# First full version of the deformable-convolution plus mixture-of-experts block: one hand-synchronised program per engine, pipelined over 46 slots

A Trainium2 kernel in raw Bass, reviewed for correctness before it was run.

## The reference

~~~python
import numpy as np
import jax
import jax.numpy as jnp
def _softmax(x, axis=-1):
    return jax.nn.softmax(x, axis=axis)
def _gelu(x):
    return jax.nn.gelu(x, approximate=True)
def _silu(x):
    return jax.nn.silu(x)
def _sigmoid(x):
    return jax.nn.sigmoid(x)
def _layernorm(x, axis=-1, eps=1e-05):
    m = jnp.mean(x, axis=axis, keepdims=True)
    v = jnp.var(x, axis=axis, keepdims=True)
    return (x - m) / jnp.sqrt(v + eps)
def _scatter_add(tgt, idx, src, axis=0):
    return tgt.at[idx].add(src)
def _segment_sum(src, seg, n):
    return jax.ops.segment_sum(src, seg, n)
kernel_name = 'mk_metaformer_d1_conv_nchw256_r4_8d0fac'
def setup_inputs(seed: int=0):
    np.random.seed(seed)
    _w = jnp.asarray
    def _rec_inputs():
        import jax
        import jax.numpy as jnp
        _gk = jax.random.key(seed)
        x = -0.0002928 + 1 * jax.random.normal(jax.random.fold_in(_gk, 1), (4, 64, 16, 16), jnp.float32)
        return x
    x = _rec_inputs()
    def _L0_conv_setup():
        import jax, jax.numpy as jnp
        import numpy as np
        K_SIZE = 3
        STRIDE = 1
        DIL = 1
        PAD = (K_SIZE - 1) // 2 * DIL
        OFF_PAD = (K_SIZE - 1) // 2
        KK = K_SIZE * K_SIZE
        def _bilinear_sample(x, ys, xs):
            B, C, H, W = x.shape
            _, K, Ho, Wo = ys.shape
            y0 = jnp.floor(ys)
            x0 = jnp.floor(xs)
            y1, x1 = (y0 + 1.0, x0 + 1.0)
            wy1 = ys - y0
            wy0 = 1.0 - wy1
            wx1 = xs - x0
            wx0 = 1.0 - wx1
            x_flat = x.reshape(B, C, H * W)
            def gather_term(yi, xi, wt):
                valid = (yi >= 0) & (yi < H) & (xi >= 0) & (xi < W)
                yc = jnp.clip(yi, 0, H - 1).astype(jnp.int32)
                xc = jnp.clip(xi, 0, W - 1).astype(jnp.int32)
                idx = (yc * W + xc).reshape(B, -1)
                g = jax.vmap(lambda xf, i: xf[:, i])(x_flat, idx)
                w = (wt * valid.astype(wt.dtype)).reshape(B, 1, -1)
                return g * w
            out = gather_term(y0, x0, wy0 * wx0) + gather_term(y0, x1, wy0 * wx1) + gather_term(y1, x0, wy1 * wx0) + gather_term(y1, x1, wy1 * wx1)
            return out.reshape(B, C, K, Ho, Wo)
        def _dcn_v2(x, w_off, b_off, w_dcn):
            B, C, H, W = x.shape
            om = jax.lax.conv_general_dilated(x, w_off, (STRIDE, STRIDE), [(OFF_PAD, OFF_PAD)] * 2, dimension_numbers=('NCHW', 'OIHW', 'NCHW')) + b_off[None, :, None, None]
            offset = om[:, :2 * KK]
            mask = jax.nn.sigmoid(om[:, 2 * KK:])
            Ho, Wo = (offset.shape[2], offset.shape[3])
            off = offset.reshape(B, KK, 2, Ho, Wo)
            off_y, off_x = (off[:, :, 0], off[:, :, 1])
            kh = (jnp.arange(KK) // K_SIZE).astype(jnp.float32)
            kw = (jnp.arange(KK) % K_SIZE).astype(jnp.float32)
            py = (jnp.arange(Ho) * STRIDE - PAD).astype(jnp.float32)
            px = (jnp.arange(Wo) * STRIDE - PAD).astype(jnp.float32)
            ys = py[None, None, :, None] + (kh * DIL)[None, :, None, None] + off_y
            xs = px[None, None, None, :] + (kw * DIL)[None, :, None, None] + off_x
            sampled = _bilinear_sample(x, ys, xs)
            sampled = sampled * mask[:, None]
            w = w_dcn.reshape(w_dcn.shape[0], C, KK)
            return jnp.einsum('bckhw,ock->bohw', sampled, w)
        key = jax.random.key(seed)
        k1, k2, k3, k4 = jax.random.split(key, 4)
        B, C, H, W = (4, 64, 16, 16)
        O = 64
        x = jax.random.normal(k1, (B, C, H, W), jnp.float32)
        w_off = jax.random.normal(k2, (3 * KK, C, K_SIZE, K_SIZE), jnp.float32) * 0.01
        b_off = jax.random.normal(k3, (3 * KK,), jnp.float32) * 0.01
        w_dcn = jax.random.normal(k4, (O, C, K_SIZE, K_SIZE), jnp.float32) * (1.0 / np.sqrt(C * KK))
        return {'x': x, 'w_off': w_off, 'b_off': b_off, 'w_dcn': w_dcn}
    _L0_conv_all = _L0_conv_setup()
    _L0_conv_in = {k: v for k, v in _L0_conv_all.items() if k in ('w_off', 'b_off', 'w_dcn')}
    del _L0_conv_all
    def _L0_ffn_setup():
        import jax, jax.numpy as jnp
        import numpy as np
        TOP_K = 2
        key = jax.random.key(seed)
        ks = jax.random.split(key, 4)
        B, L, D, H, E = (8, 1024, 64, 256, 8)
        s = 0.02
        return {'x': jax.random.normal(ks[0], (B, L, D), jnp.float32), 'Wg': jax.random.normal(ks[1], (D, E), jnp.float32) * s, 'bg': jnp.zeros((E,), jnp.float32), 'W1': jax.random.normal(ks[2], (E, D, H), jnp.float32) * s, 'b1': jnp.zeros((E, H), jnp.float32), 'W2': jax.random.normal(ks[3], (E, H, D), jnp.float32) * s, 'b2': jnp.zeros((E, D), jnp.float32)}
    _L0_ffn_all = _L0_ffn_setup()
    _L0_ffn_in = {k: v for k, v in _L0_ffn_all.items() if k in ('Wg', 'bg', 'W1', 'b1', 'W2', 'b2')}
    del _L0_ffn_all
    return {'x': x, 'L0_conv_w_off': _L0_conv_in['w_off'], 'L0_conv_b_off': _L0_conv_in['b_off'], 'L0_conv_w_dcn': _L0_conv_in['w_dcn'], 'L0_ffn_Wg': _L0_ffn_in['Wg'], 'L0_ffn_bg': _L0_ffn_in['bg'], 'L0_ffn_W1': _L0_ffn_in['W1'], 'L0_ffn_b1': _L0_ffn_in['b1'], 'L0_ffn_W2': _L0_ffn_in['W2'], 'L0_ffn_b2': _L0_ffn_in['b2']}
def reference(x, L0_conv_w_off, L0_conv_b_off, L0_conv_w_dcn, L0_ffn_Wg, L0_ffn_bg, L0_ffn_W1, L0_ffn_b1, L0_ffn_W2, L0_ffn_b2):
    import jax
    import jax.numpy as jnp
    def _L0_conv_ref(x, w_off, b_off, w_dcn):
        import jax, jax.numpy as jnp
        import numpy as np
        K_SIZE = 3
        STRIDE = 1
        DIL = 1
        PAD = (K_SIZE - 1) // 2 * DIL
        OFF_PAD = (K_SIZE - 1) // 2
        KK = K_SIZE * K_SIZE
        def _bilinear_sample(x, ys, xs):
            B, C, H, W = x.shape
            _, K, Ho, Wo = ys.shape
            y0 = jnp.floor(ys)
            x0 = jnp.floor(xs)
            y1, x1 = (y0 + 1.0, x0 + 1.0)
            wy1 = ys - y0
            wy0 = 1.0 - wy1
            wx1 = xs - x0
            wx0 = 1.0 - wx1
            x_flat = x.reshape(B, C, H * W)
            def gather_term(yi, xi, wt):
                valid = (yi >= 0) & (yi < H) & (xi >= 0) & (xi < W)
                yc = jnp.clip(yi, 0, H - 1).astype(jnp.int32)
                xc = jnp.clip(xi, 0, W - 1).astype(jnp.int32)
                idx = (yc * W + xc).reshape(B, -1)
                g = jax.vmap(lambda xf, i: xf[:, i])(x_flat, idx)
                w = (wt * valid.astype(wt.dtype)).reshape(B, 1, -1)
                return g * w
            out = gather_term(y0, x0, wy0 * wx0) + gather_term(y0, x1, wy0 * wx1) + gather_term(y1, x0, wy1 * wx0) + gather_term(y1, x1, wy1 * wx1)
            return out.reshape(B, C, K, Ho, Wo)
        def _dcn_v2(x, w_off, b_off, w_dcn):
            B, C, H, W = x.shape
            om = jax.lax.conv_general_dilated(x, w_off, (STRIDE, STRIDE), [(OFF_PAD, OFF_PAD)] * 2, dimension_numbers=('NCHW', 'OIHW', 'NCHW')) + b_off[None, :, None, None]
            offset = om[:, :2 * KK]
            mask = jax.nn.sigmoid(om[:, 2 * KK:])
            Ho, Wo = (offset.shape[2], offset.shape[3])
            off = offset.reshape(B, KK, 2, Ho, Wo)
            off_y, off_x = (off[:, :, 0], off[:, :, 1])
            kh = (jnp.arange(KK) // K_SIZE).astype(jnp.float32)
            kw = (jnp.arange(KK) % K_SIZE).astype(jnp.float32)
            py = (jnp.arange(Ho) * STRIDE - PAD).astype(jnp.float32)
            px = (jnp.arange(Wo) * STRIDE - PAD).astype(jnp.float32)
            ys = py[None, None, :, None] + (kh * DIL)[None, :, None, None] + off_y
            xs = px[None, None, None, :] + (kw * DIL)[None, :, None, None] + off_x
            sampled = _bilinear_sample(x, ys, xs)
            sampled = sampled * mask[:, None]
            w = w_dcn.reshape(w_dcn.shape[0], C, KK)
            return jnp.einsum('bckhw,ock->bohw', sampled, w)
        return _dcn_v2(x, w_off, b_off, w_dcn)
    def _L0_ffn_ref(x, Wg, bg, W1, b1, W2, b2):
        import jax, jax.numpy as jnp
        import numpy as np
        TOP_K = 2
        B, L, D = x.shape
        E = W1.shape[0]
        xf = x.reshape(-1, D)
        gate_logits = xf @ Wg + bg
        top_w, top_i = jax.lax.top_k(gate_logits, TOP_K)
        top_w = jax.nn.softmax(top_w, axis=-1)
        w_dense = jnp.sum(jax.nn.one_hot(top_i, E, dtype=xf.dtype) * top_w[..., None], axis=1)
        out = jnp.zeros_like(xf)
        for e in range(E):
            h = jax.nn.gelu(xf @ W1[e] + b1[e], approximate=False)
            out = out + w_dense[:, e:e + 1] * (h @ W2[e] + b2[e])
        return out.reshape(B, L, D)
    def _gn(v, G=32, eps=1e-05):
        B_, C_, H_, W_ = v.shape
        g = v.reshape(B_, G, C_ // G, H_, W_)
        m = jnp.mean(g, axis=(2, 3, 4), keepdims=True)
        s = jnp.var(g, axis=(2, 3, 4), keepdims=True)
        return ((g - m) / jnp.sqrt(s + eps)).reshape(v.shape)
    def _ln_c(v, eps=1e-06):
        m = jnp.mean(v, axis=1, keepdims=True)
        s = jnp.var(v, axis=1, keepdims=True)
        return (v - m) / jnp.sqrt(s + eps)
    def _ln_t(v, eps=1e-05):
        m = jnp.mean(v, axis=-1, keepdims=True)
        s = jnp.var(v, axis=-1, keepdims=True)
        return (v - m) / jnp.sqrt(s + eps)
    def _to_tokens(v):
        B_, C_, H_, W_ = v.shape
        return v.reshape(B_, C_, H_ * W_).transpose(0, 2, 1)
    def _from_tokens(t, like):
        B_, C_, H_, W_ = like.shape
        return t.transpose(0, 2, 1).reshape(B_, C_, H_, W_)
    x = x + _L0_conv_ref(_ln_c(x), L0_conv_w_off, L0_conv_b_off, L0_conv_w_dcn)
    t = _to_tokens(x)
    t = t + _L0_ffn_ref(_ln_t(t), L0_ffn_Wg, L0_ffn_bg, L0_ffn_W1, L0_ffn_b1, L0_ffn_W2, L0_ffn_b2)
    x = _from_tokens(t, x)
    return x
_drawn_inputs = setup_inputs
def setup_inputs(seed=0):
    import zlib
    import numpy as np
    out = dict(_drawn_inputs(seed))
    spreads = {'L0_ffn_bg': (0.0, 0.1), 'L0_ffn_b1': (0.0, 0.711), 'L0_ffn_b2': (0.0, 0.1)}
    factors = {'L0_conv_b_off': 8.0, 'L0_ffn_W1': 3.224, 'L0_ffn_W2': 2.67}
    for name, (base, spread) in spreads.items():
        noise = np.random.default_rng([zlib.crc32(name.encode()), seed]).standard_normal(out[name].shape)
        drawn = base * np.exp(spread * noise) if base else spread * noise
        out[name] = jnp.asarray(drawn.astype(out[name].dtype))
    for name, factor in factors.items():
        out[name] = (out[name] * factor).astype(out[name].dtype)
    return out
~~~

## The kernel

A first version; none has passed the check yet.

The kernel computes the whole block for four images on one core: channel norm, modulated deformable 3x3 convolution, residual, token norm, top-2 gate and eight-expert GELU FFN. Bilinear sampling becomes a dense product of row hats and column hats, transposed on the tensor engine and multiplied with per-tap values. Operands of most matmuls are split into high and low float32r parts to keep near-fp32 accuracy. A slot schedule, one slot per image and tap, places the next image's preparation and the previous image's gate and FFN between the taps, and cross-engine edges are ordered by counting semaphores.

~~~python
from contextlib import ExitStack
import concourse.bass as bass
from concourse import mybir
F32 = mybir.dt.float32
F32R = mybir.dt.float32r
I32 = mybir.dt.int32
U32 = mybir.dt.uint32
ACT = mybir.ActivationFunctionType
ALU = mybir.AluOpType
P = 128
NB, C, H, W = 4, 64, 16, 16
HW = H * W
NT = HW // P
KS = 3
TAPS = KS * KS
OM = 3 * TAPS
O = 64
E, HID = 8, 256
HC = HID // P
PAIRS = E // 2
ST = HW // P
RPT = P // W
HP, WP = H + 2, W + 2
GROUP = 3
UNITS = TAPS // GROUP
SLOTS = NB * TAPS
STEPS = E * HC
CHAIN = 4
TAIL = 9
V_PIECES = [(st, lo, n) for st in range(ST) for lo, n in ((0, 5), (5, 4))]
LN_C_EPS, LN_T_EPS = 1e-6, 1e-5
AT_RING, A_RING, H_RING, TMP_RING = 3, 3, 3, 4
def tasks(slot):
    b, k = divmod(slot, TAPS)
    found = []
    n, after = b + 1, b - 1
    if n < NB:
        found += {0: [("conv", n)], 1: [("offsets", n)], 2: [("mask", n)]}.get(k, [])
        if 3 <= k < 3 + len(V_PIECES):
            found.append(("value", n, k - 3))
    if 0 <= after < NB:
        found += {0: [("residual", after)], 1: [("stats", after)], 2: [("norm", after)],
                  3: [("stack", after)], 4: [("gate", after)], 5: [("top", after)],
                  6: [("weights", after)], 7: [("spread", after, 0)],
                  8: [("spread", after, 1)]}.get(k, [])
    return found
def ffn_steps(slot):
    b, k = divmod(slot - TAPS - CHAIN, TAPS)
    if b < 0 or b >= NB:
        return []
    if b == NB - 1:
        return [(b, i) for i in range(STEPS)] if k == 0 else []
    return [(b, i) for i in range(STEPS * k // TAPS, STEPS * (k + 1) // TAPS)]
LAST_SLOT = NB * TAPS + TAPS
def metaformer_kernel(nc, x_tok, x_ch, w_off, b_off, w_dcn, wg, bg, w1, b1, w2, b2, out):
    ctx = ExitStack()
    with ctx:
        def sb(name, shape, dt=F32):
            return ctx.enter_context(nc.sbuf_tensor(name, shape, dt))
        def ps(name):
            return ctx.enter_context(nc.psum_tensor(name, [P, 512], F32))
        def sem(name):
            return ctx.enter_context(nc.semaphore(name))
        xt = sb("xt", [P, NB * NT, C])
        xc = sb("xc", [C, NB, HW])
        woff_raw = sb("woff_raw", [P, TAPS, OM])
        wdcn_raw = sb("wdcn_raw", [P, TAPS, O])
        w1_raw = sb("w1_raw", [P, E, HID])
        wg_raw = sb("wg_raw", [P, E])
        boff_bc = sb("boff_bc", [P, OM])
        bg_bc = sb("bg_bc", [P, E])
        b1_col = sb("b1_col", [P, STEPS])
        b2_col = sb("b2_col", [P, PAIRS])
        w2_sb = sb("w2_sb", [P, E, HC, O])
        woff = sb("woff", [P, TAPS, 2 * OM], F32R)
        wdcn_hi = sb("wdcn_hi", [P, TAPS, O], F32R)
        wdcn_lo = sb("wdcn_lo", [P, TAPS, O], F32R)
        w1_hi = sb("w1_hi", [P, E, HID], F32R)
        w1_lo = sb("w1_lo", [P, E, HID], F32R)
        wg_hl = sb("wg_hl", [P, 2 * E], F32R)
        ident = sb("ident", [P, P])
        fold = sb("fold", [P, O])
        sel_f = sb("sel_f", [2 * E, PAIRS, 2, O])
        sel = sb("sel", [2 * E, PAIRS, 2 * O], F32R)
        grid = sb("grid", [P, W])
        eight = sb("eight", [P, E])
        power = sb("power", [P, NB * NT])
        pidx = sb("pidx", [P, 1], I32)
        prow_i = sb("prow_i", [P, 1], I32)
        pcol_i = sb("pcol_i", [P, 1], I32)
        prow = sb("prow", [P, 1])
        pcol = sb("pcol", [P, 1])
        tapyx = sb("tapyx", [P, 2 * TAPS])
        base = sb("base", [P, NT, OM])
        st1 = sb("st1", [P, NB * NT, 6])
        mv1 = sb("mv1", [P, NB * NT, 2])
        ve1 = sb("ve1", [P, NB * NT])
        rs1 = sb("rs1", [P, NB * NT])
        xn1 = sb("xn1", [P, NB * NT, C])
        xn1_hl = sb("xn1_hl", [P, NB * NT, 2 * C], F32R)
        xpad = sb("xpad", [P, NB, HP, WP], F32R)
        xflat = sb("xflat", [P, NB, HW], F32R)
        om_sb = sb("om_sb", [2 * OM, 2, HW])
        pos_a = sb("pos_a", [P, NT, OM])
        pos = sb("pos", [P, 2, NT, OM])
        tanh_m = sb("tanh_m", [P, 2, NT, TAPS])
        mask = sb("mask", [P, 2, NT, TAPS])
        dist = sb("dist", [P, NT, 2 * TAPS, W])
        adist = sb("adist", [P, NT, 2 * TAPS, W])
        hats = sb("hats", [P, 2, NT, 2 * TAPS, W])
        haty = sb("haty", [P, 2, NT, TAPS, W])
        at = sb("at", [P, AT_RING, NT, GROUP, HW])
        a_hi = sb("a_hi", [P, A_RING, ST, HW], F32R)
        a_lo = sb("a_lo", [P, A_RING, ST, HW], F32R)
        v_hl = sb("v_hl", [P, NB, ST, TAPS, 2 * O], F32R)
        c1 = sb("c1", [O, 2, HW])
        c2 = sb("c2", [O, 2, HW])
        t1 = sb("t1", [O, NB, HW])
        st2 = sb("st2", [P, NT, 6])
        mv2 = sb("mv2", [P, 2, NT, 2])
        ve2 = sb("ve2", [P, 2, NT])
        rs2 = sb("rs2", [P, 2, NT])
        xn2 = sb("xn2", [P, NT, C])
        xn2_hl = sb("xn2_hl", [P, NT, 2 * C], F32R)
        x2s = sb("x2s", [P, 2, HW], F32R)
        lg_sb = sb("lg_sb", [2 * E, HW])
        lg_a = sb("lg_a", [P, NT, E])
        logit = sb("logit", [P, NT, E])
        top = sb("top", [P, NT, 8])
        topi = sb("topi", [P, NT, 8], U32)
        topf = sb("topf", [P, NT, 2])
        diff = sb("diff", [P, NT])
        tanh_d = sb("tanh_d", [P, NT])
        pw = sb("pw", [P, NT, 2])
        onehot = sb("onehot", [P, NT, 2, E])
        gated = sb("gated", [P, NT, 2, E])
        wd = sb("wd", [P, NT, E])
        wd_hl = sb("wd_hl", [P, NT, 2 * E], F32R)
        wt = sb("wt", [2 * E, HW], F32R)
        spread = sb("spread", [P, 2, PAIRS, HW])
        hid = sb("hid", [P, H_RING, HW])
        tmp = sb("tmp", [P, TMP_RING, HW])
        ya = sb("ya", [P, 3, HW])
        fin = sb("fin", [O, NB, HW])
        bank_t = [ps("bank_t0"), ps("bank_t1")]
        bank_o = ps("bank_o")
        bank_p = ps("bank_p")
        bank_c = ps("bank_c")
        bank_h = [ps("bank_h0"), ps("bank_h1")]
        bank_y = ps("bank_y")
        V0_BANKS = [bank_c, bank_y, bank_o, bank_h[1]]
        ld_xt0, ld_xt1, ld_xc, ld_woff, ld_wdcn = (sem(n) for n in ("ld_xt0", "ld_xt1", "ld_xc", "ld_woff", "ld_wdcn"))
        ld_w1, ld_w2, ld_wg, ld_boff, ld_bias = (sem(n) for n in ("ld_w1", "ld_w2", "ld_wg", "ld_boff", "ld_bias"))
        pool_const = sem("pool_const")
        base_ready, woff_ready, wdcn_ready, wg_ready, w1_ready, fold_ready, sel_ready = (
            sem(n) for n in ("base_ready", "woff_ready", "wdcn_ready", "wg_ready", "w1_ready", "fold_ready", "sel_ready"))
        dve_chain, act_chain, pool_chain = sem("dve_chain"), sem("act_chain"), sem("pool_chain")
        var1, rstd1, xn1_ready, xn1T, xpad_ready, xflat_ready = (
            sem(n) for n in ("var1", "rstd1", "xn1_ready", "xn1T", "xpad_ready", "xflat_ready"))
        om_done, om_saved, omT, pos_ready, tanh_done, dist_ready, hats_ready, haty_ready = (
            sem(n) for n in ("om_done", "om_saved", "omT", "pos_ready", "tanh_done", "dist_ready", "hats_ready", "haty_ready"))
        v_done, v_hi, v_lo = sem("v_done"), sem("v_hi"), sem("v_lo")
        at_dve, at_pool = sem("at_dve"), sem("at_pool")
        tap_T, tap_hi, tap_lo, tap_mm = sem("tap_T"), sem("tap_hi"), sem("tap_lo"), sem("tap_mm")
        lo_half, t1_ready, t1T, var2, rstd2, xn2_ready, xn2T, x2s_ready = (
            sem(n) for n in ("lo_half", "t1_ready", "t1T", "var2", "rstd2", "xn2_ready", "xn2T", "x2s_ready"))
        lg_done, lg_saved, lgT, diff_ready, tanh_d_done, wd_ready, wdT, wt_ready, spread_done, spread_ready = (
            sem(n) for n in ("lg_done", "lg_saved", "lgT", "diff_ready", "tanh_d_done", "wd_ready", "wdT", "wt_ready",
                             "spread_done", "spread_ready"))
        h_done, h_ready, y_done, tmp_ready, ya_ready, fold_done, fin_ready, stored = (
            sem(n) for n in ("h_done", "h_ready", "y_done", "tmp_ready", "ya_ready", "fold_done", "fin_ready", "stored"))
        CONSTS = 8
        block = ctx.enter_context(nc.Block())
        @block.sync
        def _(sp):
            sp.dma_start(xt[:, 0:NT, :], x_tok[:, 0:NT, :]).then_inc(ld_xt0, 16)
            sp.dma_start(xt[:, NT:, :], x_tok[:, NT:, :]).then_inc(ld_xt1, 16)
            sp.dma_start(boff_bc[:, :], b_off.partition_broadcast(P)).then_inc(ld_boff, 16)
            for half in range(2):
                sp.dma_start(wdcn_raw[half * C:(half + 1) * C, :, :], w_dcn).then_inc(ld_wdcn, 16)
            sp.dma_start(xc[:, :, :], x_ch).then_inc(ld_xc, 16)
            for half in range(2):
                sp.dma_start(wg_raw[half * C:(half + 1) * C, :], wg).then_inc(ld_wg, 16)
            sp.dma_start(bg_bc[:, :], bg.partition_broadcast(P)).then_inc(ld_bias, 16)
            sp.dma_start(b1_col[:, :], b1).then_inc(ld_bias, 16)
            sp.dma_start(b2_col[:, :], b2).then_inc(ld_bias, 16)
            for half in range(2):
                sp.dma_start(w1_raw[half * C:(half + 1) * C, :, :], w1).then_inc(ld_w1, 16)
            sp.dma_start(w2_sb[:, :, :, :], w2).then_inc(ld_w2, 16)
            for b in range(NB):
                sp.wait_ge(fin_ready, b + 1)
                sp.dma_start(out[b], fin[:, b, :]).then_inc(stored, 16)
            sp.wait_ge(stored, 16 * NB)
        @block.gpsimd
        def _(pool):
            pool.memset(ident[:, :], 0.0).then_inc(pool_const, 1)
            pool.wait_ge(pool_const, 1)
            pool.affine_select(out=ident[:, :], in_=ident[:, :], compare_op=ALU.not_equal, fill=1.0, base=0,
                               pattern=[[-1, P]], channel_multiplier=1).then_inc(pool_const, 1)
            pool.memset(power[:, :], -0.5).then_inc(pool_const, 1)
            pool.iota(pidx[:, :], pattern=[[0, 1]], base=0, channel_multiplier=1).then_inc(pool_const, 1)
            pool.iota(grid[:, :], pattern=[[1, W]], base=0, channel_multiplier=0,
                      allow_small_or_imprecise_dtypes=True).then_inc(pool_const, 1)
            pool.iota(tapyx[:, 0:TAPS], pattern=[[1, KS], [0, KS]], base=-1, channel_multiplier=0,
                      allow_small_or_imprecise_dtypes=True).then_inc(pool_const, 1)
            pool.iota(tapyx[:, TAPS:], pattern=[[0, KS], [1, KS]], base=-1, channel_multiplier=0,
                      allow_small_or_imprecise_dtypes=True).then_inc(pool_const, 1)
            pool.memset(xpad[:, :, :, :].bitcast(F32), 0.0).then_inc(pool_const, 1)
            def rstd(var, src, dst, n, ready):
                pool.wait_ge(var, n)
                pool.wait_ge(pool_const, 3)
                pool.tensor_tensor(dst, src, power[:, 0:src.shape[1]], ALU.pow).then_inc(ready, 1)
            rstd(var1, ve1[:, 0:NT], rs1[:, 0:NT], 1, rstd1)
            rstd(var1, ve1[:, NT:], rs1[:, NT:], 2, rstd1)
            pool.iota(eight[:, :], pattern=[[1, E]], base=0, channel_multiplier=0,
                      allow_small_or_imprecise_dtypes=True).then_inc(sel_ready, 1)
            pool.memset(sel_f[:, :, :, :], 0.0).then_inc(pool_chain, 1)
            for i, row in enumerate((0, -E)):
                pool.wait_ge(pool_chain, i + 1)
                last = pool.affine_select(out=sel_f[:, :, :, :], in_=sel_f[:, :, :, :], compare_op=ALU.not_equal, fill=1.0,
                                          base=row, pattern=[[-2, PAIRS], [-1, 2], [0, O]], channel_multiplier=1)
                last.then_inc(pool_chain, 1)
            pool.wait_ge(pool_chain, 3)
            pool.tensor_copy(sel[:, :, :], sel_f[:, :, :, :].rearrange("r j e o -> r j (e o)")).then_inc(sel_ready, 1)
            def product(u):
                b, g = divmod(u, UNITS)
                if g == 0:
                    pool.wait_ge(haty_ready, b + 1)
                if u >= AT_RING:
                    pool.wait_ge(tap_T, GROUP * (u - AT_RING + 1))
                ks = slice(g * GROUP, (g + 1) * GROUP)
                pool.tensor_tensor(
                    at[:, u % AT_RING, 1, :, :].rearrange("p k (y x) -> p k y x", x=W),
                    haty[:, b % 2, 1, ks, :].unsqueeze(3).broadcast_to([P, GROUP, H, W]),
                    hats[:, b % 2, 1, TAPS + g * GROUP:TAPS + (g + 1) * GROUP, :].unsqueeze(2).broadcast_to([P, GROUP, H, W]),
                    ALU.mult).then_inc(at_pool, 1)
            product(0)
            pool.wait_ge(ld_w1, 32)
            for e in range(E):
                pool.tensor_copy(w1_hi[:, e, :], w1_raw[:, e, :]).then_inc(pool_chain, 1)
                if e in (0, 4):
                    product(1 + e // 4)
                pool.wait_ge(pool_chain, 4 + e)
                pool.tensor_tensor(w1_lo[:, e, :], w1_raw[:, e, :], w1_hi[:, e, :].bitcast(F32), ALU.subtract).then_inc(w1_ready, 1)
            for slot in range(LAST_SLOT + 1):
                if slot % GROUP == 0 and UNITS <= slot // GROUP + 1 < NB * UNITS:
                    product(slot // GROUP + 1)
                for task, b, *_ in tasks(slot):
                    if task == "stats":
                        rstd(var2, ve2[:, b % 2, :], rs2[:, b % 2, :], b + 1, rstd2)
                for b, i in ffn_steps(slot):
                    j = i // (2 * HC)
                    if i % (2 * HC) == 2 * HC - 1 and j > 0:
                        pool.wait_ge(tmp_ready, PAIRS * b + j + 1)
                        if j > 1:
                            pool.wait_ge(ya_ready, (PAIRS - 1) * b + j - 1)
                        elif b > 0:
                            pool.wait_ge(fold_done, b)
                        prev = tmp[:, 0, :] if j == 1 else ya[:, j - 2, :]
                        pool.tensor_tensor(ya[:, j - 1, :], prev, tmp[:, j, :], ALU.add).then_inc(ya_ready, 1)
        @block.scalar
        def _(act):
            for half in range(2):
                act.dma_start(woff_raw[half * C:(half + 1) * C, :, :], w_off).then_inc(ld_woff, 16)
            act.wait_ge(pool_const, 3)
            act.activation(tanh_d[:, 0:1], power[:, 0:1], ACT.Tanh).then_inc(act_chain, 1)
            chain = [1]
            def chained(ins):
                chain[0] += 1
                ins.then_inc(act_chain, 1)
                act.wait_ge(act_chain, chain[0])
            def pad_image(b, bank, col):
                act.wait_ge(xn1T, b + 1)
                act.wait_ge(pool_const, CONSTS)
                act.activation(xpad[:, b, 1:1 + H, 1:1 + W],
                               bank[:, col:col + HW].rearrange("p (y x) -> p y x", x=W), ACT.Copy).then_inc(xpad_ready, 1)
                act.activation(xflat[:, b, :], bank[:, col:col + HW], ACT.Copy).then_inc(xflat_ready, 1)
            def save_offsets(b):
                act.wait_ge(om_done, b + 1)
                act.activation(om_sb[:, b % 2, :], bank_p[0:2 * OM, 0:HW], ACT.Copy).then_inc(om_saved, 1)
            def hat_steps(b):
                act.wait_ge(pos_ready, b + 1)
                act.activation(tanh_m[:, b % 2, :, :], pos[:, b % 2, :, 2 * TAPS:], ACT.Tanh, scale=0.5).then_inc(tanh_done, 1)
                act.wait_ge(dist_ready, b + 1)
                chained(act.activation(adist[:, :, :, :], dist[:, :, :, :], ACT.Abs))
                act.activation(hats[:, b % 2, :, :, :], adist[:, :, :, :], ACT.Relu, bias=1.0, scale=-1.0).then_inc(hats_ready, 1)
            def value_hi(b, piece):
                st, k0, n = V_PIECES[piece]
                bank = V0_BANKS[piece] if b == 0 else bank_p
                act.wait_ge(v_done, len(V_PIECES) * b + piece + 1)
                act.activation(v_hl[:, b, st, k0:k0 + n, 0:O], bank[:, 0:n * O].rearrange("p (k o) -> p k o", o=O),
                               ACT.Copy).then_inc(v_hi, 1)
            pad_image(0, bank_p, 0)
            save_offsets(0)
            hat_steps(0)
            for piece in range(len(V_PIECES)):
                value_hi(0, piece)
            pad_image(1, bank_h[0], 0)
            pad_image(2, bank_h[0], HW)
            pad_image(3, bank_h[1], 0)
            for slot in range(LAST_SLOT + 1):
                if slot < SLOTS:
                    act.wait_ge(tap_T, slot + 1)
                    if slot >= A_RING:
                        act.wait_ge(tap_mm, slot - A_RING + 1)
                    act.activation(a_hi[:, slot % A_RING, :, :].rearrange("p s t -> p (s t)"), bank_t[slot % 2][:, :],
                                   ACT.Copy).then_inc(tap_hi, 1)
                for task, b, *more in tasks(slot):
                    if task == "conv":
                        save_offsets(b)
                    elif task == "offsets":
                        hat_steps(b)
                    elif task == "value":
                        value_hi(b, *more)
                    elif task == "residual":
                        act.wait_ge(tap_mm, TAPS * (b + 1))
                        if b >= 2:
                            act.wait_ge(t1_ready, b - 1)
                        act.activation(c1[:, b % 2, :], bank_o[O:2 * O, 0:HW], ACT.Copy).then_inc(lo_half, 1)
                    elif task == "stack":
                        act.wait_ge(xn2T, b + 1)
                        if b >= 2:
                            act.wait_ge(h_done, STEPS * (b - 1))
                        act.activation(x2s[:, b % 2, :], bank_c[:, 0:HW], ACT.Copy).then_inc(x2s_ready, 1)
                    elif task == "gate":
                        act.wait_ge(lg_done, b + 1)
                        act.activation(lg_sb[:, :], bank_c[0:2 * E, 0:HW], ACT.Copy).then_inc(lg_saved, 1)
                    elif task == "top":
                        act.wait_ge(diff_ready, b + 1)
                        act.activation(tanh_d[:, :], diff[:, :], ACT.Tanh, scale=0.5).then_inc(tanh_d_done, 1)
                    elif task == "weights":
                        act.wait_ge(wdT, b + 1)
                        act.activation(wt[:, :], bank_c[0:2 * E, 0:HW], ACT.Copy).then_inc(wt_ready, 1)
                    elif task == "spread":
                        half, = more
                        act.wait_ge(spread_done, 2 * b + half + 1)
                        if b >= 2:
                            act.wait_ge(tmp_ready, PAIRS * (b - 1))
                        act.activation(spread[:, b % 2, 2 * half:2 * half + 2, :].rearrange("p j t -> p (j t)"),
                                       bank_c[:, :], ACT.Copy).then_inc(spread_ready, 1)
                for b, i in ffn_steps(slot):
                    n = STEPS * b + i
                    act.wait_ge(h_done, n + 1)
                    if n == 0:
                        act.wait_ge(ld_bias, 48)
                    if n >= H_RING:
                        act.wait_ge(y_done, n - H_RING + 1)
                    act.activation(hid[:, n % H_RING, :], bank_h[n % 2][:, 0:HW], ACT.Gelu, bias=b1_col[:, i:i + 1]).then_inc(h_ready, 1)
        @block.vector
        def _(dve):
            chain = [0]
            def chained(ins):
                chain[0] += 1
                ins.then_inc(dve_chain, 1)
                dve.wait_ge(dve_chain, chain[0])
            def norm_stats(tiles, ready):
                for t in tiles:
                    last = dve.bn_stats(st1[:, t, :], xt[:, t, :])
                chained(last)
                for t in tiles:
                    last = dve.bn_aggr(mv1[:, t, :], st1[:, t, :])
                chained(last)
                a, z = tiles[0], tiles[-1] + 1
                dve.tensor_scalar(ve1[:, a:z], mv1[:, a:z, 1], LN_C_EPS, None, ALU.add).then_inc(ready, 1)
            def norm_apply(tiles, n):
                dve.wait_ge(rstd1, n)
                for t in tiles:
                    last = dve.tensor_scalar(xn1[:, t, :], xt[:, t, :], mv1[:, t, 0:1], rs1[:, t:t + 1], ALU.subtract, ALU.mult)
                chained(last)
                a, z = tiles[0], tiles[-1] + 1
                chained(dve.tensor_copy(xn1_hl[:, a:z, 0:C], xn1[:, a:z, :]))
                dve.tensor_tensor(xn1_hl[:, a:z, C:], xn1[:, a:z, :], xn1_hl[:, a:z, 0:C].bitcast(F32),
                                  ALU.subtract).then_inc(xn1_ready, 1)
            def make_base():
                dve.wait_ge(pool_const, 7)
                dve.tensor_scalar(prow_i[:, :], pidx[:, :], 4, None, ALU.arith_shift_right)
                chained(dve.tensor_scalar(pcol_i[:, :], pidx[:, :], W - 1, None, ALU.bitwise_and))
                dve.tensor_copy(prow[:, :], prow_i[:, :])
                chained(dve.tensor_copy(pcol[:, :], pcol_i[:, :]))
                dve.wait_ge(ld_boff, 16)
                chained(dve.tensor_scalar(tapyx[:, 0:TAPS], tapyx[:, 0:TAPS], prow[:, 0:1], None, ALU.add))
                chained(dve.tensor_scalar(tapyx[:, TAPS:], tapyx[:, TAPS:], pcol[:, 0:1], None, ALU.add))
                for j in range(NT):
                    dve.tensor_scalar(base[:, j, 0:TAPS], tapyx[:, 0:TAPS], float(j * RPT), None, ALU.add)
                    dve.tensor_copy(base[:, j, TAPS:2 * TAPS], tapyx[:, TAPS:])
                    last = dve.memset(base[:, j, 2 * TAPS:], 0.0)
                chained(last)
                dve.tensor_tensor(base[:, :, :], base[:, :, :], boff_bc[:, :].unsqueeze(1).broadcast_to([P, NT, OM]),
                                  ALU.add).then_inc(base_ready, 1)
            def positions(b):
                dve.wait_ge(omT, b + 1)
                chained(dve.tensor_tensor(pos_a[:, :, :], bank_p[:, 0:NT * 2 * OM].rearrange("p (j m) -> p j m", j=NT)[:, :, 0:OM],
                                          base[:, :, :], ALU.add))
                dve.tensor_tensor(pos[:, b % 2, :, :], bank_p[:, 0:NT * 2 * OM].rearrange("p (j m) -> p j m", j=NT)[:, :, OM:],
                                  pos_a[:, :, :], ALU.add).then_inc(pos_ready, 1)
                dve.wait_ge(pos_ready, b + 1)
                if b > 0:
                    dve.wait_ge(hats_ready, b)
                dve.tensor_tensor(dist[:, :, :, :],
                                  pos[:, b % 2, :, 0:2 * TAPS].unsqueeze(3).broadcast_to([P, NT, 2 * TAPS, W]),
                                  grid[:, :].unsqueeze(1).unsqueeze(1).broadcast_to([P, NT, 2 * TAPS, W]),
                                  ALU.subtract).then_inc(dist_ready, 1)
            def masked_hats(b):
                dve.wait_ge(tanh_done, b + 1)
                chained(dve.tensor_scalar(mask[:, b % 2, :, :], tanh_m[:, b % 2, :, :], 0.5, 0.5, ALU.mult, ALU.add))
                dve.wait_ge(hats_ready, b + 1)
                dve.tensor_tensor(haty[:, b % 2, :, :, :], hats[:, b % 2, :, 0:TAPS, :],
                                  mask[:, b % 2, :, :].unsqueeze(3).broadcast_to([P, NT, TAPS, H]), ALU.mult).then_inc(haty_ready, 1)
            def product(u):
                b, g = divmod(u, UNITS)
                if g == 0:
                    dve.wait_ge(haty_ready, b + 1)
                if u >= AT_RING:
                    dve.wait_ge(tap_T, GROUP * (u - AT_RING + 1))
                ks = slice(g * GROUP, (g + 1) * GROUP)
                dve.tensor_tensor(
                    at[:, u % AT_RING, 0, :, :].rearrange("p k (y x) -> p k y x", x=W),
                    haty[:, b % 2, 0, ks, :].unsqueeze(3).broadcast_to([P, GROUP, H, W]),
                    hats[:, b % 2, 0, TAPS + g * GROUP:TAPS + (g + 1) * GROUP, :].unsqueeze(2).broadcast_to([P, GROUP, H, W]),
                    ALU.mult).then_inc(at_dve, 1)
            def value_lo(b, piece):
                st, k0, n = V_PIECES[piece]
                bank = V0_BANKS[piece] if b == 0 else bank_p
                dve.wait_ge(v_hi, len(V_PIECES) * b + piece + 1)
                dve.tensor_tensor(v_hl[:, b, st, k0:k0 + n, O:], bank[:, 0:n * O].rearrange("p (k o) -> p k o", o=O),
                                  v_hl[:, b, st, k0:k0 + n, 0:O].bitcast(F32), ALU.subtract).then_inc(v_lo, 1)
            def split(hi, lo, raw, ready):
                chained(dve.tensor_copy(hi, raw))
                dve.tensor_tensor(lo, raw, hi.bitcast(F32), ALU.subtract).then_inc(ready, 1)
            first, rest = list(range(NT)), list(range(NT, NB * NT))
            dve.wait_ge(ld_xt0, 16)
            norm_stats(first, var1)
            dve.wait_ge(ld_woff, 32)
            split(woff[:, :, 0:OM], woff[:, :, OM:], woff_raw[:, :, :], woff_ready)
            norm_apply(first, 1)
            make_base()
            dve.wait_ge(ld_wdcn, 32)
            split(wdcn_hi[:, :, :], wdcn_lo[:, :, :], wdcn_raw[:, :, :], wdcn_ready)
            dve.wait_ge(base_ready, 1)
            positions(0)
            dve.wait_ge(ld_xt1, 16)
            norm_stats(rest, var1)
            masked_hats(0)
            product(0)
            for piece in range(len(V_PIECES)):
                value_lo(0, piece)
            norm_apply(rest, 2)
            product(1)
            product(2)
            dve.wait_ge(ld_wg, 32)
            split(wg_hl[:, 0:E], wg_hl[:, E:], wg_raw[:, :], wg_ready)
            dve.tensor_copy(fold[0:O, :], ident[0:O, 0:O])
            dve.tensor_copy(fold[O:, :], ident[O:, O:]).then_inc(fold_ready, 1)
            for slot in range(LAST_SLOT + 1):
                if slot < SLOTS:
                    dve.wait_ge(tap_hi, slot + 1)
                    dve.tensor_tensor(a_lo[:, slot % A_RING, :, :].rearrange("p s t -> p (s t)"), bank_t[slot % 2][:, :],
                                      a_hi[:, slot % A_RING, :, :].bitcast(F32).rearrange("p s t -> p (s t)"),
                                      ALU.subtract).then_inc(tap_lo, 1)
                if slot % GROUP == 0 and UNITS <= slot // GROUP + 1 < NB * UNITS:
                    product(slot // GROUP + 1)
                for task, b, *more in tasks(slot):
                    if task == "offsets":
                        positions(b)
                    elif task == "mask":
                        masked_hats(b)
                    elif task == "value":
                        value_lo(b, *more)
                    elif task == "residual":
                        if b == 0:
                            dve.wait_ge(ld_xc, 16)
                        dve.wait_ge(lo_half, b + 1)
                        chained(dve.tensor_tensor(c2[:, b % 2, :], c1[:, b % 2, :], xc[:, b, :], ALU.add))
                        dve.tensor_tensor(t1[:, b, :], bank_o[0:O, 0:HW], c2[:, b % 2, :], ALU.add).then_inc(t1_ready, 1)
                    elif task == "stats":
                        dve.wait_ge(t1T, b + 1)
                        for j in range(NT):
                            last = dve.bn_stats(st2[:, j, :], bank_c[:, j * O:(j + 1) * O])
                        chained(last)
                        for j in range(NT):
                            last = dve.bn_aggr(mv2[:, b % 2, j, :], st2[:, j, :])
                        chained(last)
                        dve.tensor_scalar(ve2[:, b % 2, :], mv2[:, b % 2, :, 1], LN_T_EPS, None, ALU.add).then_inc(var2, 1)
                    elif task == "norm":
                        dve.wait_ge(rstd2, b + 1)
                        for j in range(NT):
                            last = dve.tensor_scalar(xn2[:, j, :], bank_c[:, j * O:(j + 1) * O], mv2[:, b % 2, j, 0:1],
                                                     rs2[:, b % 2, j:j + 1], ALU.subtract, ALU.mult)
                        chained(last)
                        if b > 0:
                            dve.wait_ge(xn2T, b)
                        split(xn2_hl[:, :, 0:C], xn2_hl[:, :, C:], xn2[:, :, :], xn2_ready)
                    elif task == "top":
                        dve.wait_ge(lgT, b + 1)
                        if b == 0:
                            dve.wait_ge(ld_bias, 48)
                        lg = bank_c[:, 0:NT * 2 * E].rearrange("p (j m) -> p j m", j=NT)
                        chained(dve.tensor_tensor(lg_a[:, :, :], lg[:, :, 0:E],
                                                  bg_bc[:, :].unsqueeze(1).broadcast_to([P, NT, E]), ALU.add))
                        chained(dve.tensor_tensor(logit[:, :, :], lg[:, :, E:], lg_a[:, :, :], ALU.add))
                        for j in range(NT):
                            last = dve.max(top[:, j, :], logit[:, j, :])
                        chained(last)
                        dve.tensor_tensor(diff[:, :], top[:, :, 0], top[:, :, 1], ALU.subtract).then_inc(diff_ready, 1)
                        for j in range(NT):
                            last = dve.max_index(topi[:, j, :], top[:, j, :], logit[:, j, :])
                        chained(last)
                        chained(dve.tensor_copy(topf[:, :, :], topi[:, :, 0:2]))
                        if b == 0:
                            dve.wait_ge(sel_ready, 1)
                        dve.tensor_tensor(onehot[:, :, :, :], eight[:, :].unsqueeze(1).unsqueeze(1).broadcast_to([P, NT, 2, E]),
                                          topf[:, :, :].unsqueeze(3).broadcast_to([P, NT, 2, E]), ALU.is_equal)
                        dve.wait_ge(tanh_d_done, b + 1)
                        dve.tensor_scalar(pw[:, :, 0], tanh_d[:, :], 0.5, 0.5, ALU.mult, ALU.add)
                        chained(dve.tensor_scalar(pw[:, :, 1], tanh_d[:, :], -0.5, 0.5, ALU.mult, ALU.add))
                        chained(dve.tensor_tensor(gated[:, :, :, :], onehot[:, :, :, :],
                                                  pw[:, :, :].unsqueeze(3).broadcast_to([P, NT, 2, E]), ALU.mult))
                        chained(dve.tensor_tensor(wd[:, :, :], gated[:, :, 0, :], gated[:, :, 1, :], ALU.add))
                        split(wd_hl[:, :, 0:E], wd_hl[:, :, E:], wd[:, :, :], wd_ready)
                for b, i in ffn_steps(slot):
                    if i % (2 * HC) == 2 * HC - 1:
                        j = i // (2 * HC)
                        dve.wait_ge(y_done, STEPS * b + i + 1)
                        dve.wait_ge(spread_ready, 2 * b + j // 2 + 1)
                        if b > 0:
                            dve.wait_ge(ya_ready, (PAIRS - 1) * (b - 1) + max(j, 1))
                        dve.scalar_tensor_tensor(tmp[:, j, :], bank_y[:, 0:HW], b2_col[:, j:j + 1], spread[:, b % 2, j, :],
                                                 ALU.add, ALU.mult).then_inc(tmp_ready, 1)
                    if i == STEPS - 1:
                        dve.wait_ge(fold_done, b + 1)
                        dve.tensor_tensor(fin[:, b, :], bank_c[0:O, 0:HW], t1[:, b, :], ALU.add).then_inc(fin_ready, 1)
        @block.tensor
        def _(pe):
            released = {}
            def take(name, sem_, value):
                if name in released:
                    pe.wait_ge(*released[name])
                released[name] = (sem_, value)
            def transpose_xn(b, bank, col):
                pe.wait_ge(xn1_ready, 1 if b == 0 else 2)
                for j in range(NT):
                    last = pe.transpose(bank[:, col + j * P:col + (j + 1) * P], xn1_hl[:, NT * b + j, :].bitcast(F32), ident[:, :])
                last.then_inc(xn1T, 1)
            def conv(b):
                take("p", om_saved, b + 1)
                pe.wait_ge(xpad_ready, b + 1)
                for k in range(TAPS):
                    ky, kx = divmod(k, KS)
                    last = pe.matmul(bank_p[0:2 * OM, 0:HW], woff[:, k, :], xpad[:, b, ky:ky + H, kx:kx + W],
                                     start=(k == 0), stop=(k == TAPS - 1))
                last.then_inc(om_done, 1)
            def transpose_om(b):
                take("p", pos_ready, b + 1)
                for j in range(NT):
                    last = pe.transpose(bank_p[:, j * 2 * OM:(j + 1) * 2 * OM], om_sb[:, b % 2, j * P:(j + 1) * P],
                                        ident[0:2 * OM, 0:2 * OM])
                last.then_inc(omT, 1)
            def value(b, piece):
                st, k0, n = V_PIECES[piece]
                count = len(V_PIECES) * b + piece + 1
                if b == 0:
                    bank = V0_BANKS[piece]
                    released[("c", "y", "o", "h1")[piece]] = (v_lo, count)
                else:
                    bank = bank_p
                    take("p", v_lo, count)
                pe.wait_ge(wdcn_ready, 1)
                pe.wait_ge(xflat_ready, b + 1)
                src = xflat[:, b, st * P:(st + 1) * P]
                pe.matmul(bank[:, 0:n * O], src, wdcn_hi[:, k0:k0 + n, :], start=True, stop=False)
                pe.matmul(bank[:, 0:n * O], src, wdcn_lo[:, k0:k0 + n, :], start=False, stop=True).then_inc(v_done, 1)
            pe.wait_ge(pool_const, 2)
            released["p"] = (xflat_ready, 1)
            transpose_xn(0, bank_p, 0)
            pe.wait_ge(woff_ready, 1)
            conv(0)
            transpose_om(0)
            for piece in range(len(V_PIECES)):
                value(0, piece)
            transpose_xn(1, bank_h[0], 0)
            pe.wait_ge(xflat_ready, 2)
            transpose_xn(2, bank_h[0], HW)
            pe.wait_ge(v_lo, len(V_PIECES))
            transpose_xn(3, bank_h[1], 0)
            def sample(slot):
                b, k = divmod(slot, TAPS)
                pe.wait_ge(tap_lo, slot + 1)
                if k == 0:
                    pe.wait_ge(v_lo, len(V_PIECES) * (b + 1))
                    if b > 0:
                        pe.wait_ge(t1_ready, b)
                for st in range(ST):
                    for part in (a_hi, a_lo):
                        last = pe.matmul(bank_o[:, 0:HW], v_hl[:, b, st, k, :], part[:, slot % A_RING, st, :],
                                         start=(k == 0 and st == 0 and part is a_hi),
                                         stop=(k == TAPS - 1 and st == ST - 1 and part is a_lo))
                last.then_inc(tap_mm, 1)
            def hidden(b, i):
                n = STEPS * b + i
                e, c = divmod(i, HC)
                if n == 0:
                    pe.wait_ge(w1_ready, E)
                    pe.wait_ge(xflat_ready, NB)
                if i == 0:
                    pe.wait_ge(x2s_ready, b + 1)
                if n >= 2:
                    pe.wait_ge(h_ready, n - 1)
                pe.matmul(bank_h[n % 2][:, 0:HW], w1_hi[:, e, c * P:(c + 1) * P], x2s[:, b % 2, :], start=True, stop=False)
                pe.matmul(bank_h[n % 2][:, 0:HW], w1_lo[:, e, c * P:(c + 1) * P], x2s[:, b % 2, :], start=False, stop=True).then_inc(h_done, 1)
            def expert_out(n):
                b, i = divmod(n, STEPS)
                e, c = divmod(i, HC)
                if n == 0:
                    pe.wait_ge(ld_w2, 16)
                if i % (2 * HC) == 0:
                    take("y", tmp_ready, PAIRS * b + i // (2 * HC) + 1)
                pe.wait_ge(h_ready, n + 1)
                half = O * (e % 2)
                pe.matmul(bank_y[half:half + O, 0:HW], w2_sb[:, e, c, :], hid[:, n % H_RING, :],
                          start=(c == 0), stop=(c == HC - 1)).then_inc(y_done, 1)
                if i == STEPS - 1:
                    take("c", fin_ready, b + 1)
                    pe.wait_ge(ya_ready, (PAIRS - 1) * (b + 1))
                    pe.wait_ge(fold_ready, 1)
                    pe.matmul(bank_c[0:O, 0:HW], fold[:, :], ya[:, PAIRS - 2, :], start=True, stop=True).then_inc(fold_done, 1)
            pending = []
            for slot in range(LAST_SLOT + 1):
                if slot < SLOTS:
                    if slot % GROUP == 0:
                        pe.wait_ge(at_dve, slot // GROUP + 1)
                        pe.wait_ge(at_pool, slot // GROUP + 1)
                    if slot >= 2:
                        pe.wait_ge(tap_lo, slot - 1)
                    for st in range(ST):
                        for j in range(NT):
                            last = pe.transpose(bank_t[slot % 2][:, st * HW + j * P:st * HW + (j + 1) * P],
                                                at[:, slot // GROUP % AT_RING, j, slot % GROUP, st * P:(st + 1) * P], ident[:, :])
                    last.then_inc(tap_T, 1)
                if 1 <= slot <= SLOTS:
                    sample(slot - 1)
                for task, b, *more in tasks(slot):
                    if task == "conv":
                        conv(b)
                    elif task == "offsets":
                        pe.wait_ge(om_saved, b + 1)
                        transpose_om(b)
                    elif task == "value":
                        value(b, *more)
                    elif task == "stats":
                        take("c", xn2_ready, b + 1)
                        pe.wait_ge(t1_ready, b + 1)
                        for j in range(NT):
                            last = pe.transpose(bank_c[:, j * O:(j + 1) * O], t1[:, b, j * P:(j + 1) * P], ident[0:O, 0:O])
                        last.then_inc(t1T, 1)
                    elif task == "stack":
                        take("c", x2s_ready, b + 1)
                        pe.wait_ge(xn2_ready, b + 1)
                        for j in range(NT):
                            last = pe.transpose(bank_c[:, j * P:(j + 1) * P], xn2_hl[:, j, :].bitcast(F32), ident[:, :])
                        last.then_inc(xn2T, 1)
                    elif task == "gate":
                        take("c", lg_saved, b + 1)
                        pe.wait_ge(wg_ready, 1)
                        pe.wait_ge(x2s_ready, b + 1)
                        pe.matmul(bank_c[0:2 * E, 0:HW], wg_hl[:, :], x2s[:, b % 2, :], start=True, stop=True).then_inc(lg_done, 1)
                    elif task == "top":
                        pe.wait_ge(lg_saved, b + 1)
                        take("c", wd_ready, b + 1)
                        for j in range(NT):
                            last = pe.transpose(bank_c[:, j * 2 * E:(j + 1) * 2 * E], lg_sb[:, j * P:(j + 1) * P], ident[0:2 * E, 0:2 * E])
                        last.then_inc(lgT, 1)
                    elif task == "weights":
                        take("c", wt_ready, b + 1)
                        pe.wait_ge(wd_ready, b + 1)
                        for j in range(NT):
                            last = pe.transpose(bank_c[0:2 * E, j * P:(j + 1) * P], wd_hl[:, j, :].bitcast(F32), ident[:, :])
                        last.then_inc(wdT, 1)
                    elif task == "spread":
                        half, = more
                        take("c", spread_ready, 2 * b + half + 1)
                        pe.wait_ge(wt_ready, b + 1)
                        pe.wait_ge(sel_ready, 2)
                        for j in range(2):
                            last = pe.matmul(bank_c[:, j * HW:(j + 1) * HW], sel[:, 2 * half + j, :], wt[:, :], start=True, stop=True)
                        last.then_inc(spread_done, 1)
                for b, i in ffn_steps(slot):
                    hidden(b, i)
                    pending.append(STEPS * b + i)
                    if len(pending) > 1:
                        expert_out(pending.pop(0))
            while pending:
                expert_out(pending.pop(0))
def kernel(**inputs):
    import numpy as np
    import concourse.bacc as bacc
    from concourse.bass_utils import run_bass_kernel_spmd
    x = np.asarray(inputs["x"])
    w_off = np.asarray(inputs["L0_conv_w_off"])
    b_off = np.asarray(inputs["L0_conv_b_off"])
    order = np.concatenate([np.arange(TAPS) * 2, np.arange(TAPS) * 2 + 1, np.arange(2 * TAPS, 3 * TAPS)])
    arrays = {
        "x_tok": x.reshape(NB, C, NT, P).transpose(3, 0, 2, 1).reshape(P, NB * NT, C),
        "x_ch": x.reshape(NB, C, HW).transpose(1, 0, 2),
        "w_off": w_off[order].reshape(OM, C, TAPS).transpose(1, 2, 0),
        "b_off": b_off[order],
        "w_dcn": np.asarray(inputs["L0_conv_w_dcn"]).reshape(O, C, TAPS).transpose(1, 2, 0),
        "wg": np.asarray(inputs["L0_ffn_Wg"]),
        "bg": np.asarray(inputs["L0_ffn_bg"]),
        "w1": np.asarray(inputs["L0_ffn_W1"]).transpose(1, 0, 2),
        "b1": np.asarray(inputs["L0_ffn_b1"]).reshape(STEPS, P).T,
        "w2": np.asarray(inputs["L0_ffn_W2"]).reshape(E, HC, P, O).transpose(2, 0, 1, 3),
        "b2": np.asarray(inputs["L0_ffn_b2"]).reshape(PAIRS, 2 * O).T,
    }
    arrays = {f"in_{n}": np.ascontiguousarray(a) for n, a in arrays.items()}
    nc = bacc.Bacc("TRN2", target_bir_lowering=False, num_devices=1)
    args = [nc.dram_tensor(n, a.shape, mybir.dt.from_np(a.dtype), kind="ExternalInput").ap() for n, a in arrays.items()]
    out = nc.dram_tensor("out_0", (NB, C, HW), F32, kind="ExternalOutput").ap()
    metaformer_kernel(nc, *args, out)
    r = run_bass_kernel_spmd(nc, [arrays], core_ids=[0])
    return r.results[0]["out_0"].reshape(NB, C, H, W)
~~~

## The check

The check is the build for the chip, then a run in the instruction-level simulator with its race detector on. The run must end, and the outputs must be finite and agree with the reference within bounds. The ways it can end:

A. it passes
B. a data race: two accesses to the same memory (SBUF, PSUM or DRAM) that nothing orders, a PSUM bank conflict among them
C. a semaphore race: a wait that different increments can meet, or an increment or clear that is not ordered with a wait and can change what the wait sees
D. deadlock or hang: instructions wait on each other for ever, whether the build finds the cycle, the simulator stops, or the run times out
E. NaN or inf turns up in an output or on the way
F. wrong values: finite, but they differ from the reference by more than the check allows
G. a read of memory that was never written or still holds another tile's data, or an access out of bounds
H. the build refuses the kernel: no space, an operand or instruction that the hardware rules do not allow, or a check of the builder such as low-precision accumulation
I. the chip stops the program with an error

## The review, before the run

**Slot schedule (least trusted).** `tasks` and `ffn_steps` fix each engine's program order, so every wait must be met by work that does not sit behind it.

For image `after`, the stages run at slots 9(after+1)+0..8: residual, stats, norm, stack, gate, top, weights, spread 0, spread 1. The FFN starts at `divmod(slot - TAPS - CHAIN, TAPS)`, which is slot 13 for image 0.

Image 0:
- Steps per slot from 13 are 1, 2, 2, 2, 1, 2, 2, 2, 2, so the first pair ends with i=3 at slot 15.
- There DVE waits `spread_ready` 1, which ACT produces at slot 16.
- `top` has already run on DVE at slot 14, and the slot 15 `a_lo` precedes the FFN work. PE can therefore reach spread(0,0) at slot 16 before `expert_out(4)`.
- This closes, narrowly. Images 1 and 2 repeat it.

Image 3 takes the special branch `[(b, i) for i in range(STEPS)] if k == 0`:
- k == 0 for b = 3 is slot 13+27 = 40, so all 16 steps land there.
- Its own stages are gate 40, top 41, weights 42, spread 43 and 44.
- At slot 40, i=3, DVE executes `dve.wait_ge(spread_ready, 2 * b + j // 2 + 1)`, which is 7. Images 0 to 2 supplied six.
- The seventh comes from ACT after `spread_done` 7, which needs `wt_ready` 4, `wdT` 4 and `wd_ready` 4.
- `wd_ready` 4 is incremented only by DVE's own `top` at slot 41, behind the wait. That is a cycle.

The other engines stop too:
- PE stops in `expert_out(52)`, where `take("y", ...)` waits `tmp_ready` 13 and the count is 12.
- ACT stops at gelu 54, which wants `h_done` 55.
- Pool wants `tmp_ready` 14.
- SP wants `fin_ready` 4 and has 3.

`TAIL = 9` is unused, while `LAST_SLOT` is 45, the first slot at which this burst could run.

**PSUM banks.** All eight are used.
- `bank_t`: PE waits `tap_lo` slot-1, and ACT and DVE read in turn through `tap_hi`.
- `bank_o`: ACT reads, then DVE after `lo_half`; the next image waits `t1_ready`.
- `bank_p` and `bank_c`: every `take` waits for the previous reader, including the fold that lands between gate and top.
- `bank_h`: `h_ready` n-1. The start-up reuse waits `xflat_ready` 2 and `v_lo` 4.
- `bank_y`: the two experts of a pair use partitions 0–63 and 64–127, so their start flags clear different quadrants, as the Trainium skill's "PSUM — Partial Sum Buffer" describes.

**Rings.**
- `at` waits `tap_T` 3(u-2).
- `a_hi` waits `tap_mm` slot-2.
- `hid` waits `y_done` n-2.
- `tmp` waits `ya_ready`, and `ya` waits `fold_done`.
- `spread` waits `tmp_ready` 4(b-1).
- `x2s` waits `h_done` 16(b-1).
- `hats`, `haty` and `dist` are ordered by the tap chain or by `hats_ready`.

All of these are safe.

**Same-engine hazards.** Dependent DVE operations go through `chained` or a wait on their own ready semaphore. The `adist` pair on ACT and the `sel_f` and `w1` chains on Pool also wait. `pool_chain` reaches 3 before the `w1` loop, so 4+e is right.

**Semaphores.** Each compute semaphore has one incrementing engine. Shared DMA semaphores are waited at their full totals (32, 48, 64). No reachable over-count was found.

**Start-up.** Pool's second `rstd` waits for DVE's second `norm_stats`. From Pool that needs only the constants and the first `rstd`, which Pool has already issued, so it closes.

**Space, shapes and layout.** SBUF comes to roughly 184 KiB per partition, under the usable 208. Offset reordering, token mapping (t = 128j + p), hi/lo stacking and the `sel` and `fold` patterns agree with the reference.

**Uninitialised reads.** The `xpad` border is cleared before ACT writes (`CONSTS`), and each bank is read only where it was written.

**Numerics.** Hi/lo splits give near-fp32 gate logits, so top-2 selection should hold. Hats outside the grid vanish, matching the validity mask.

**Residual doubt.** The build could reject a float32r operand form, or Pool's `ALU.pow`, before anything runs.

A 1%, B 4%, C 1%, D 84%, E 1%, F 1%, G 1%, H 6%, I 1%

Forecast: D.

## The result

The version deadlocked.

~~~text
DeadlockException: Deadlock detected!
simulate(): machine quiescent with 5 timeline(s) still parked — deadlock:
  core 0 I-1115: parked on SemWait { wait: SyncWait { sync_type: semaphore, id: 161, ant_name: Some("spread_ready"), wait_mode: sem_ge_imm, wait_value: Some(7), wait_reg: None }, receive_overhead_ns: 11 }
  core 0 I-195: parked on SemWait { wait: SyncWait { sync_type: semaphore, id: 165, ant_name: Some("tmp_ready"), wait_mode: sem_ge_imm, wait_value: Some(14), wait_reg: None }, receive_overhead_ns: 8 }
  core 0 I-2098: parked on SemWait { wait: SyncWait { sync_type: semaphore, id: 165, ant_name: Some("tmp_ready"), wait_mode: sem_ge_imm, wait_value: Some(13), wait_reg: None }, receive_overhead_ns: 12 }
  core 0 I-609: parked on SemWait { wait: SyncWait { sync_type: semaphore, id: 162, ant_name: Some("h_done"), wait_mode: sem_ge_imm, wait_value: Some(55), wait_reg: None }, receive_overhead_ns: 4 }
  core 0 I-73: parked on SemWait { wait: SyncWait { sync_type: semaphore, id: 168, ant_name: Some("fin_ready"), wait_mode: sem_ge_imm, wait_value: Some(4), wait_reg: None }, receive_overhead_ns: 0 }
  Core 0: PE waits for DVE, DVE waits for ACT, ACT waits for PE.
  Core 0: PE is stuck at I-2098 (EventSemaphore, just before kernel.py:619): tmp_ready (Sem165) is 12 and must be >= 13. DVE I-1116 (TensorScalarPtr, kernel.py:527) would add 1, but comes 1 instruction after I-1115, where DVE is stuck; 3 more instructions would add to it.
  Core 0: DVE is stuck at I-1115 (EventSemaphore, just before kernel.py:527): spread_ready (Sem161) is 6 and must be >= 7. ACT I-644 (Activation, kernel.py:339) would add 1, but comes 23 instructions after I-609, where ACT is stuck; 1 more instruction would add to it.
  Core 0: ACT is stuck at I-609 (EventSemaphore, just before kernel.py:348): h_done (Sem162) is 54 and must be >= 55. PE I-2102 (Matmult, kernel.py:609) would add 1, but comes 3 instructions after I-2098, where PE is stuck; 9 more instructions would add to it.
  Core 0: SP is stuck at I-73 (DMACopy, kernel.py:192): fin_ready (Sem168) is 3 and must be >= 4. DVE I-1130 (TensorTensor, kernel.py:531) would add 1, but comes 8 instructions after I-1115, where DVE is stuck.
  Core 0: PL is stuck at I-195 (EventSemaphore, just before kernel.py:260): tmp_ready (Sem165) is 12 and must be >= 14. DVE I-1116 (TensorScalarPtr, kernel.py:527) would add 1, but comes 1 instruction after I-1115, where DVE is stuck; 3 more instructions would add to it.
~~~

## The repair

A later version passed the same check. Against the failing version:

~~~diff
--- before.py
+++ after.py
@@ -49,7 +49,8 @@
     if b < 0 or b >= NB:
         return []
     if b == NB - 1:
-        return [(b, i) for i in range(STEPS)] if k == 0 else []
+        ends = [0, 2, 4, 5, 8, STEPS]
+        return [(b, i) for i in range(ends[k], ends[k + 1])] if k < len(ends) - 1 else []
     return [(b, i) for i in range(STEPS * k // TAPS, STEPS * (k + 1) // TAPS)]
 LAST_SLOT = NB * TAPS + TAPS
 def metaformer_kernel(nc, x_tok, x_ch, w_off, b_off, w_dcn, wg, bg, w1, b1, w2, b2, out):
~~~

## Why

**The fault.** The cause is one line of `ffn_steps`: `return [(b, i) for i in range(STEPS)] if k == 0 else []`. For b = 3 and k = 0, `divmod(slot - TAPS - CHAIN, TAPS)` gives slot 13 + 27 = 40. All 16 FFN steps of the last image therefore stand in slot 40 of the PE, ACT, DVE and Pool programs.

The image's own gate chain, after the gate matmul itself, runs later. By `tasks`, image 3 has gate at slot 40, top at 41, weights at 42, and the two spreads at 43 and 44.

**Code order, then who waits.**
- DVE: step i=3 in slot 40 executes `dve.wait_ge(spread_ready, 2 * b + j // 2 + 1)` with b = 3 and j = 0, so it wants 7. Its `top` task, which raises `wd_ready` to 4, comes later, in slot 41.
- PE: `hidden` for i=5 makes `pending` two long, so `expert_out(52)` runs in slot 40. Its `take("y", ...)` waits for the value left by step 48, `tmp_ready` 13. PE's weights and spread tasks for image 3 come later, in slots 42 to 44.
- ACT: the Gelu of step 54, in slot 40, wants `h_done` 55. Its spread copy, which raises `spread_ready` to 7, comes later, in slot 43.

DVE thus waits for ACT's slot 43, ACT waits for PE's next `hidden`, and PE waits for the `tmp_ready` increment just behind DVE's wait. This is the tool's "PE waits for DVE, DVE waits for ACT, ACT waits for PE." Even without ACT's early stop the loop would close, since `spread_ready` 7 needs `wd_ready` 4 from DVE's own slot 41.

The counts agree. Images 0 to 2 give `spread_ready` 6, `tmp_ready` 12 and `fin_ready` 3. PE issued hidden steps 0 to 53, so `h_done` is 54. Pool, at i=7, wants `tmp_ready` 14. SP wants `fin_ready` 4. Both are only victims.

**The repair.** `ends = [0, 2, 4, 5, 8, STEPS]` places steps 0–1, 2–3, 4, 5–7 and 8–15 in slots 40 to 44. The new `return` line reads that table and leaves later slots empty.
- Step 3 is now in slot 41, behind DVE's `top`. DVE still parks on `spread_ready` 7, but `wd_ready` 4 is already out.
- Step 4 in slot 42 makes PE run `expert_out(51)`, so `y_done` reaches 52. It does not yet run `expert_out(52)`.
- Step 5, which triggers `expert_out(52)`, stands in slot 43 behind PE's first spread. ACT's spread copy in slot 43 also precedes its Gelu of step 53.
- Steps 8–15 stand in slot 44 behind the second spread, so the wait for `spread_ready` 8 at i=11 can be met.

This cures the cycle. No wait was removed or weakened, and the later version passed. Both changed parts of the hunk belong to the fix, and nothing else changed.

The start at slot 40 matters as well. In slot 39 DVE waits for `y_done` 48, which comes from `expert_out(47)`. PE runs that only when the next `hidden` lengthens `pending` (or, if none were left, after its slot loop). Moving the whole burst to slot 44 or 45 would leave DVE in slot 39 while PE waits in slot 42 for `wd_ready` 4 (not run).

The evidence does not settle whether other step tables would also pass. `TAIL` is unused and has no part in the fault.

## On a chip

Yes, the chip would hang too, because each engine runs its own instruction stream in order and these waits can never be met. This rests on the code and on the Trainium skill's "Debugging Trainium Hangs", which names an unsatisfiable set of semaphore waits as a usual cause of a hang and describes an execute that outlives its timeout. No chip run is shown.

## The review in hindsight

The review was right. The deciding step was to put real slot numbers on image 3's special branch: gate to spread at 40 to 44 against all 16 steps at slot 40. It then set DVE's wait for `spread_ready` 7 before DVE's own `top`. Its predicted stops for PE, ACT, Pool and SP match the tool's report value for value.

There is one real flaw: "`LAST_SLOT` is 45, the first slot at which this burst could run." It assumed that only the burst's need for the spreads fixes its place. Within a slot the tasks precede the FFN steps, so slot 44 would already satisfy that need.

Neither slot works, however. `if len(pending) > 1` keeps `expert_out(47)` back until image 3's first `hidden`. DVE in slot 39 waits for that step's `y_done` 48, and PE in slot 42 would wait for DVE's `top`. Reading `pending` across the image boundary shows this before any run. A repair taken from that sentence would have deadlocked again (not run).

## What to carry to other kernels

When a software pipeline has a special branch for its last item, redo the slot arithmetic for that item alone. For each engine, place every wait against the task that feeds it, counting tasks that the same engine runs in later slots. Check both directions: work moved too early waits on its own later input, and work moved too late can hold back a delayed step, such as the one left in `pending`, that an earlier item still needs. Regular items that close narrowly say nothing about the drain.
